# # Split of the second gelu's totals into two PSUM banks and two DVE stages, with the front-bank schedule of a block step shifted

A Trainium2 kernel in raw Bass, reviewed for correctness before it was run.

## The reference

~~~python
import numpy as np
import jax
import jax.numpy as jnp
def _softmax(x, axis=-1):
    return jax.nn.softmax(x, axis=axis)
def _gelu(x):
    return jax.nn.gelu(x, approximate=True)
def _silu(x):
    return jax.nn.silu(x)
def _sigmoid(x):
    return jax.nn.sigmoid(x)
def _layernorm(x, axis=-1, eps=1e-05):
    m = jnp.mean(x, axis=axis, keepdims=True)
    v = jnp.var(x, axis=axis, keepdims=True)
    return (x - m) / jnp.sqrt(v + eps)
def _scatter_add(tgt, idx, src, axis=0):
    return tgt.at[idx].add(src)
def _segment_sum(src, seg, n):
    return jax.ops.segment_sum(src, seg, n)
kernel_name = 'mk_seq_preln_d1_jaxref_r4_cb5bee'
def setup_inputs(seed: int=0):
    np.random.seed(seed)
    _w = jnp.asarray
    def _L0_attn_setup():
        import jax, jax.numpy as jnp
        import numpy as np
        H = 256
        F = 1024
        B, S = (4, 1024)
        EPS = 1e-05
        def _layernorm(x, scale, bias):
            mu = jnp.mean(x, axis=-1, keepdims=True)
            var = jnp.var(x, axis=-1, keepdims=True)
            return (x - mu) * jax.lax.rsqrt(var + EPS) * scale + bias
        key = jax.random.key(seed)
        ks = jax.random.split(key, 4)
        x = jax.random.normal(ks[0], (B, S, H), dtype=jnp.float32)
        W_ret = jax.random.normal(ks[1], (H, H), dtype=jnp.float32) * 0.02
        b_ret = jnp.zeros((H,), dtype=jnp.float32)
        ln1_scale = jnp.ones((H,), dtype=jnp.float32)
        ln1_bias = jnp.zeros((H,), dtype=jnp.float32)
        W1 = jax.random.normal(ks[2], (H, F), dtype=jnp.float32) * 0.02
        b1 = jnp.zeros((F,), dtype=jnp.float32)
        W2 = jax.random.normal(ks[3], (F, H), dtype=jnp.float32) * 0.02
        b2 = jnp.zeros((H,), dtype=jnp.float32)
        ln2_scale = jnp.ones((H,), dtype=jnp.float32)
        ln2_bias = jnp.zeros((H,), dtype=jnp.float32)
        return {'x': x, 'W_ret': W_ret, 'b_ret': b_ret, 'ln1_scale': ln1_scale, 'ln1_bias': ln1_bias, 'W1': W1, 'b1': b1, 'W2': W2, 'b2': b2, 'ln2_scale': ln2_scale, 'ln2_bias': ln2_bias}
    _L0_attn_in = _L0_attn_setup()
    def _L0_ffn_setup():
        import jax, jax.numpy as jnp
        import numpy as np
        EPS = 1e-06
        LN_EPS = 1e-05
        def _absmean_core(W):
            gamma = jnp.mean(jnp.abs(W)) + EPS
            Ws = W / gamma
            Wq = jnp.sign(Ws) * jnp.minimum(jnp.round(jnp.abs(Ws)), 1.0)
            return (Wq, gamma)
        @jax.custom_vjp
        def absmean(W):
            return _absmean_core(W)[0]
        def _absmean_fwd(W):
            Wq, gamma = _absmean_core(W)
            return (Wq, gamma)
        def _absmean_bwd(gamma, g):
            return (g / gamma,)
        absmean.defvjp(_absmean_fwd, _absmean_bwd)
        def layernorm(x, w, b, eps=LN_EPS):
            mu = jnp.mean(x, axis=-1, keepdims=True)
            var = jnp.mean((x - mu) ** 2, axis=-1, keepdims=True)
            return (x - mu) * jax.lax.rsqrt(var + eps) * w + b
        key = jax.random.key(seed)
        k1, k2, k3 = jax.random.split(key, 3)
        d, h = (256, 1024)
        B, T = (8, 512)
        return {'x': jax.random.normal(k1, (B, T, d), jnp.float32), 'W_fc': jax.random.normal(k2, (h, d), jnp.float32), 'ln_w': jnp.ones((h,), jnp.float32), 'ln_b': jnp.zeros((h,), jnp.float32), 'W_proj': jax.random.normal(k3, (d, h), jnp.float32)}
    _L0_ffn_in = _L0_ffn_setup()
    _d = {'L0_attn_x': _L0_attn_in['x'], 'L0_attn_W_ret': _L0_attn_in['W_ret'], 'L0_attn_b_ret': _L0_attn_in['b_ret'], 'L0_attn_ln1_scale': _L0_attn_in['ln1_scale'], 'L0_attn_ln1_bias': _L0_attn_in['ln1_bias'], 'L0_attn_W1': _L0_attn_in['W1'], 'L0_attn_b1': _L0_attn_in['b1'], 'L0_attn_W2': _L0_attn_in['W2'], 'L0_attn_b2': _L0_attn_in['b2'], 'L0_attn_ln2_scale': _L0_attn_in['ln2_scale'], 'L0_attn_ln2_bias': _L0_attn_in['ln2_bias'], 'L0_ffn_W_fc': _L0_ffn_in['W_fc'], 'L0_ffn_ln_w': _L0_ffn_in['ln_w'], 'L0_ffn_ln_b': _L0_ffn_in['ln_b'], 'L0_ffn_W_proj': _L0_ffn_in['W_proj']}
    _x0 = _d['L0_attn_x']
    _d['L0_attn_x'] = jax.random.normal(jax.random.fold_in(jax.random.key(seed), 1), (16, 1024, 256), dtype=_x0.dtype)
    del _x0
    return _d
def reference(L0_attn_x, L0_attn_W_ret, L0_attn_b_ret, L0_attn_ln1_scale, L0_attn_ln1_bias, L0_attn_W1, L0_attn_b1, L0_attn_W2, L0_attn_b2, L0_attn_ln2_scale, L0_attn_ln2_bias, L0_ffn_W_fc, L0_ffn_ln_w, L0_ffn_ln_b, L0_ffn_W_proj):
    def _L0_attn_ref(x, W_ret, b_ret, ln1_scale, ln1_bias, W1, b1, W2, b2, ln2_scale, ln2_bias):
        import jax, jax.numpy as jnp
        import numpy as np
        H = 256
        F = 1024
        B, S = (4, 1024)
        EPS = 1e-05
        def _layernorm(x, scale, bias):
            mu = jnp.mean(x, axis=-1, keepdims=True)
            var = jnp.var(x, axis=-1, keepdims=True)
            return (x - mu) * jax.lax.rsqrt(var + EPS) * scale + bias
        sig = jax.nn.sigmoid(jnp.einsum('bsh,hk->bsk', x, W_ret) + b_ret)
        def ema_step(carry, s_t):
            xi = 0.5 * s_t + 0.5 * carry
            return (xi, xi)
        _, ret = jax.lax.scan(ema_step, jnp.zeros((x.shape[0], x.shape[2]), x.dtype), jnp.transpose(sig, (1, 0, 2)))
        retention_output = jnp.transpose(ret, (1, 0, 2))
        h = _layernorm(x + retention_output, ln1_scale, ln1_bias)
        ffn = jnp.einsum('bsf,fh->bsh', jax.nn.gelu(jnp.einsum('bsh,hf->bsf', h, W1) + b1), W2) + b2
        out = _layernorm(h + ffn, ln2_scale, ln2_bias)
        return out
    def _L0_ffn_ref(x, W_fc, ln_w, ln_b, W_proj):
        import jax, jax.numpy as jnp
        import numpy as np
        EPS = 1e-06
        LN_EPS = 1e-05
        def _absmean_core(W):
            gamma = jnp.mean(jnp.abs(W)) + EPS
            Ws = W / gamma
            Wq = jnp.sign(Ws) * jnp.minimum(jnp.round(jnp.abs(Ws)), 1.0)
            return (Wq, gamma)
        @jax.custom_vjp
        def absmean(W):
            return _absmean_core(W)[0]
        def _absmean_fwd(W):
            Wq, gamma = _absmean_core(W)
            return (Wq, gamma)
        def _absmean_bwd(gamma, g):
            return (g / gamma,)
        absmean.defvjp(_absmean_fwd, _absmean_bwd)
        def layernorm(x, w, b, eps=LN_EPS):
            mu = jnp.mean(x, axis=-1, keepdims=True)
            var = jnp.mean((x - mu) ** 2, axis=-1, keepdims=True)
            return (x - mu) * jax.lax.rsqrt(var + eps) * w + b
        h = jnp.einsum('btd,hd->bth', x, absmean(W_fc))
        h = jax.nn.gelu(h, approximate=False)
        h = layernorm(h, ln_w, ln_b)
        return jnp.einsum('bth,dh->btd', h, absmean(W_proj))
    x = L0_attn_x
    x = x + _L0_attn_ref(_layernorm(x, axis=-1), L0_attn_W_ret, L0_attn_b_ret, L0_attn_ln1_scale, L0_attn_ln1_bias, L0_attn_W1, L0_attn_b1, L0_attn_W2, L0_attn_b2, L0_attn_ln2_scale, L0_attn_ln2_bias)
    x = x + _L0_ffn_ref(_layernorm(x, axis=-1), L0_ffn_W_fc, L0_ffn_ln_w, L0_ffn_ln_b, L0_ffn_W_proj)
    return x
_drawn_inputs = setup_inputs
def setup_inputs(seed=0):
    import zlib
    import numpy as np
    out = dict(_drawn_inputs(seed))
    spreads = {'L0_attn_b_ret': (0.0, 0.589),
     'L0_attn_ln1_scale': (1.0, 0.2),
     'L0_attn_ln1_bias': (0.0, 0.1),
     'L0_attn_b1': (0.0, 0.368),
     'L0_attn_b2': (0.0, 0.1),
     'L0_attn_ln2_scale': (1.0, 0.2),
     'L0_attn_ln2_bias': (0.0, 0.1),
     'L0_ffn_ln_w': (1.0, 0.2),
     'L0_ffn_ln_b': (0.0, 0.1)}
    factors = {}
    for name, (base, spread) in spreads.items():
        noise = np.random.default_rng([zlib.crc32(name.encode()), seed]).standard_normal(out[name].shape)
        drawn = base * np.exp(spread * noise) if base else spread * noise
        out[name] = jnp.asarray(drawn.astype(out[name].dtype))
    for name, factor in factors.items():
        out[name] = (out[name] * factor).astype(out[name].dtype)
    return out
~~~

## The kernel before

This version passed the check below.

Parts that the change does not touch are left out, as marked.

~~~python
from contextlib import ExitStack
import concourse.bass as bass
from concourse import mybir
F32 = mybir.dt.float32
F16 = mybir.dt.float16
U32 = mybir.dt.uint32
ALU = mybir.AluOpType
ACT = mybir.ActivationFunctionType
AX_X = mybir.AxisListType.X
P = 128
H = 256
F = 1024
KC = H // P
FC = F // P
TILES = 4
TOK = TILES * P
HALF = 512
NG = 4
LAG = 2
LAG2 = 3
EARLY1 = 1
EARLY = 2
SQ = 3
NORM_SCALE = 2.0 ** 10
PART_SCALE = 2.0 ** 14
GATE_SCALE = 2.0 ** 6
EPS = 1e-5
# ... lines 28 to 37 left out
def preln_retention_ffn_ternary_kernel(nc, x, W_ret, b_ret, ln1_scale, ln1_bias, W1, b1, W2, b2,
                                       ln2_scale, ln2_bias, W_fc, ln_w, ln_b, W_proj, out):
    B, S, _ = x.shape
    BLOCKS = B * S // TOK
# ... lines 42 to 44 left out
    with ExitStack() as ctx:
        def sb(name, shape, dt=F32):
            return ctx.enter_context(nc.sbuf_tensor(name, shape, dt))
        def sem(name):
            return ctx.enter_context(nc.semaphore(name))
# ... lines 50 to 94 left out
        LN = ("x", "h", "z", "1")
# ... lines 96 to 102 left out
        acc = [ctx.enter_context(nc.psum_tensor(f"acc{j}", [P, 2, H], F32)) for j in range(2)]
        ring = [ctx.enter_context(nc.psum_tensor(f"ring{j}", [P, HALF], F32)) for j in range(NG)]
        front = [ctx.enter_context(nc.psum_tensor(f"front{j}", [P, HALF], F32)) for j in range(2)]
# ... lines 106 to 129 left out
        block = ctx.enter_context(nc.Block())
        def steps(engine, step, first, between=None):
            for k in range(-2, first):
                if k == 1 and between:
# ... lines 134 to 146 left out
        def runs(k, middle, shift):
            return middle or 0 <= k.offset + shift < BLOCKS
        def add_chunk(engine, b, n, c, src, slots, done, added):
            engine.wait_ge(done, b.value(FC, c + 1))
            if c > 1:
                engine.wait_ge(added, b.value(FC - 1, c - 1))
            engine.tensor_tensor(g_sum[:, n], src[:, 0] if c == 1 else g_sum[:, n], src[:, c % slots], ALU.add)\
                .then_inc(added, 1)
        def half_pairs(b):
            return b.pair + b.offset // 2
        @block.sync
        def _(sp):
# ... lines 159 to 161 left out
            load(Step(0, 0))
            for dst, src in ((w1_raw, W1), (w2_raw, W2), (wret_raw, W_ret)):
                sp.dma_start(dst[:], src.rearrange("(c p) d -> p c d", p=P)).then_inc(w_loaded, 16)
            load(Step(0, 1))
            for dst, src in ((wfc_raw, W_fc), (wproj_raw, W_proj)):
                sp.dma_start(dst[:], src.rearrange("(c p) d -> p c d", p=P)).then_inc(q_loaded, 16)
            def step(k, middle=False):
                if runs(k, middle, 3) and runs(k, middle, 1):
# ... lines 170 to 178 left out
            with sp.Fori(0, (BLOCKS - 3 - 3) // 2) as pair:
                step(Step(pair, 3), middle=True)
                step(Step(pair, 4), middle=True)
            for k in range(BLOCKS - 3, BLOCKS + 2):
                step(Step(0, k))
# ... lines 184 to 186 left out
        def _(pool):
            pool.memset(ident[:], 0.0).then_inc(pool_setup, 1)
            pool.memset(ones[:], 1.0).then_inc(pool_setup, 1)
            pool.memset(halves[:], 0.5).then_inc(pool_setup, 1)
            pool.memset(expo[:], -0.5).then_inc(pool_setup, 1)
# ... lines 192 to 194 left out
            pool.wait_ge(dve_setup, PEAKS)
            pool.partition_all_reduce(peak_all[:], peak[:], P, bass.bass_isa.ReduceOp.max)\
                .then_inc(pool_setup, 1)
            pool.wait_ge(dve_setup, SCALES)
            def inverse_root(n, b):
                pool.wait_ge(st_ready[n], b.value(1, 1))
                pool.tensor_tensor(rstd[n][:], var_eps[n][:], expo[:], ALU.pow).then_inc(rs_done[n], 1)
                wait_alone(pool, pool_setup, 6, rs_done[n], b.value(1, 1))
            def normalise(dst, src, n, done):
                for t in range(TILES):
                    last = pool.tensor_scalar(dst[:, t], src[:, t], neg_mean[n][:, t:t + 1],
                                              rstd[n][:, t:t + 1], ALU.add, ALU.mult)
                last.then_inc(done, 1)
            def over_tiles(row):
                return row[:, None, :].to_broadcast([P, TILES, H])
            def step(k, middle=False):
                if runs(k, middle, -2):
                    b = k.shift(-2)
                    inverse_root("g", b)
                    pool.tensor_scalar(g_back[:], rstd["g"][:], gate_back[:, 0:1], None, ALU.mult)\
                        .then_inc(gback_ready, 1)
                if runs(k, middle, -1):
# ... lines 217 to 220 left out
                    if not middle and b.offset == 0:
                        pool.wait_ge(dve_setup, SETUP_END)
                    pool.tensor_tensor(x1[:, b.parity], x1[:, b.parity], over_tiles(bp_row), ALU.add)\
                        .then_inc(x1b_ready, 1)
                if runs(k, middle, 1):
                    b = k.shift(1)
                    if not middle and b.offset == 0:
                        pool.wait_ge(x_loaded[0], 16)
                    pool.tensor_tensor(x_bias[:, b.parity], x_in[:, b.parity], over_tiles(bias2_row), ALU.add)\
                        .then_inc(xbias_ready, 1)
                    inverse_root("h", b)
# ... lines 232 to 235 left out
                    pool.wait_ge(hmul_done, b.value(1, 1))
                    pool.tensor_tensor(h_res[:, b.parity], h_res[:, b.parity], over_tiles(hbias_row), ALU.add)\
                        .then_inc(hres_ready, 1)
                if runs(k, middle, 2):
                    b = k.shift(2)
                    inverse_root("x", b)
                    normalise(x0, x_in[:, b.parity], "x", x0_ready)
                if runs(k, middle, -1):
                    for c in range(1, FC):
                        add_chunk(pool, k.shift(-1), 1, c, square, SQ, squared, sq_added)
                if runs(k, middle, 0):
                    inverse_root("z", k)
# ... lines 248 to 251 left out
                    pool.wait_ge(zmul_done, k.value(1, 1))
                    pool.tensor_tensor(x1[:, k.parity], x1[:, k.parity], x_bias[:, k.parity], ALU.add)\
                        .then_inc(x1_ready, 1)
            steps(pool, step, 2)
        @block.scalar
        def _(act):
            cols = ((s1_col, ln1_scale), (bias1_col, ln1_bias), (b1_col, b1), (lnw_col, ln_w), (lnb_col, ln_b),
                    (bret_col, b_ret))
            rows = ((s1_row, ln1_scale), (hbias_row, ln1_bias), (b2_row, b2), (s2_row, ln2_scale),
                    (bias2_row, ln2_bias))
            for dst, src in cols:
                with nc.allow_non_contiguous_dma("a few hundred elements, once"):
                    act.dma_start(dst[:], src.rearrange("(c p) -> p c", p=P)).then_inc(v_loaded, 16)
            for dst, src in rows:
                act.dma_start(dst[:], src.partition_broadcast(P)).then_inc(v_loaded, 16)
            act.wait_ge(w_loaded, 16 * 3)
            act.wait_ge(dve_setup, SCALES)
# ... lines 269 to 274 left out
            for n, raw in enumerate((wfc_raw, wproj_raw)):
                act.activation(scratch[n], raw[:].rearrange("p c d -> p (c d)"), ACT.Abs,
                               accum_out=abs_sum[:, n:n + 1]).then_inc(act_setup, 1)
            def high_parts(b, dst, transposed, done):
                for m in range(KC):
                    act.wait_ge(transposed, b.value(KC, m + 1))
                    act.activation(dst[:, m], front[m][:], ACT.Copy).then_inc(done, 1)
            def gelu_second(b, c):
                act.wait_ge(up2, b.value(FC, c + 1))
# ... lines 284 to 291 left out
            def step(k, middle=False):
                for c in range(FC):
                    if runs(k, middle, 0):
                        gelu_and_high(k, c)
                    if c == X0T_AT and runs(k, middle, 1):
                        high_parts(k.shift(1), x0T_hi, x0_transposed, x0_hi)
                    if c == GATES_AT and runs(k, middle, 1):
                        for m in range(KC):
                            act.wait_ge(gates_ready, k.shift(1).value(KC, m + 1))
                            act.activation(tanh[:, m], front[m][:], ACT.Tanh, bias=bret_col[:, m:m + 1],
                                           scale=ret_scale[:, 0:1]).then_inc(tanh_ready, 1)
                    if c == X2T_AT and runs(k, middle, -1):
                        high_parts(k.shift(-1), x2T_hi, x2_transposed, x2_hi)
                if runs(k, middle, -1):
                    gelu_second(k.shift(-1), 0)
                for c in range(FC):
                    if runs(k, middle, -1):
# ... lines 309 to 314 left out
                        if c >= SQ:
                            act.wait_ge(sq_added, b.value(FC - 1, max(c - SQ, 1)))
                        act.activation(square[:, c % SQ], g2[:, c], ACT.Square).then_inc(squared, 1)
                    if c == XHAT_AT and runs(k, middle, 1):
# ... lines 319 to 321 left out
        def _(dve):
            count = [0]
            def link(instruction):
                count[0] += 1
                instruction.then_inc(dve_setup, 1)
                dve.wait_ge(dve_setup, count[0])
            def largest(n, src):
                link(dve.tensor_reduce(out=peak[:, n:n + 1], in_=src, axis=AX_X, op=ALU.max,
                                       apply_absolute_value=True))
            dve.wait_ge(v_loaded, 16 * 11)
            dve.wait_ge(w_loaded, 16 * 3)
            link(dve.tensor_reduce(out=w1_peak[:], in_=w1_raw[:], axis=AX_X, op=ALU.max,
                                   apply_absolute_value=True))
            link(dve.tensor_tensor(w1_peak[:], w1_peak[:], s1_col[:], ALU.mult))
            dve.wait_ge(pe_setup, PE_BIAS)
            link(dve.tensor_tensor(b1_col[:], front[0][:, 0:FC], b1_col[:], ALU.add))
            for n, src in enumerate((wret_raw[:].rearrange("p c n -> p (c n)"), w1_peak[:],
                                     w2_raw.rearrange("p c n -> p (c n)"), lnw_col[:], b1_col[:])):
                largest(n, src)
            assert count[0] == PEAKS
            dve.wait_ge(pool_setup, 6)
            link(dve.scalar_tensor_tensor(peak_all[:, 4:5], peak_all[:, 1:2], float(H), peak_all[:, 4:5],
                                          ALU.mult, ALU.add))
            link(dve.tensor_scalar(peak_all[:], peak_all[:], 2.0 ** -60, None, ALU.max))
            link(dve.tensor_single_scalar(pow2[:].bitcast(U32), peak_all[:].bitcast(U32), 0x7F800000,
                                          ALU.bitwise_and))
            link(dve.reciprocal(ipow2[:], pow2[:]))
            link(dve.tensor_scalar(part_inv[:], ipow2[:], PART_SCALE, None, ALU.mult))
            link(dve.tensor_scalar(w1_inv[:], s1_col[:], part_inv[:, 1:2], None, ALU.mult))
            link(dve.tensor_scalar(ret_scale[:], pow2[:, 0:1], 0.5 / (NORM_SCALE * PART_SCALE), None, ALU.mult))
            link(dve.tensor_scalar(w1_scale[:], pow2[:, 1:2], 1.0 / (NORM_SCALE * PART_SCALE), None, ALU.mult))
            link(dve.tensor_scalar(w2_scale[:], pow2[:, 2:3], pow2[:, 4:5], None, ALU.mult))
            link(dve.tensor_scalar(w2_scale[:], w2_scale[:], PART_SCALE ** -2, None, ALU.mult))
            link(dve.tensor_scalar(gate_back[:], pow2[:, 3:4], 1.0 / GATE_SCALE, None, ALU.mult))
            link(dve.tensor_scalar(gate_col[:], lnw_col[:], ipow2[:, 3:4], GATE_SCALE, ALU.mult, ALU.mult))
            link(dve.tensor_scalar(bret_col[:], bret_col[:], 0.5, None, ALU.mult))
            link(dve.tensor_scalar(s1_row[:], s1_row[:], 1.0 / NORM_SCALE, None, ALU.mult))
            link(dve.tensor_tensor(hbias_row[:], hbias_row[:], b2_row[:], ALU.add))
            assert count[0] == SCALES
            dve.wait_ge(act_setup, 1)
            link(dve.scalar_tensor_tensor(wret_lo[:], wret_raw[:], part_inv[:, 0:1], wret_hi[:],
                                          ALU.mult, ALU.subtract))
            for kc in range(KC):
                dve.wait_ge(act_setup, 2 + kc)
                link(dve.scalar_tensor_tensor(w1_lo[:, kc], w1_raw[:, kc], w1_inv[:, kc:kc + 1], w1_hi[:, kc],
                                              ALU.mult, ALU.subtract))
            dve.wait_ge(act_setup, 2 + KC)
            link(dve.scalar_tensor_tensor(w2_lo[:], w2_raw, part_inv[:, 2:3], w2_hi[:], ALU.mult, ALU.subtract))
            assert count[0] == PARTS
            def ternary():
                dve.wait_ge(pe_setup, PE_SUMS)
                link(dve.tensor_scalar(thr[:], ring[0][:, 0:2], 0.5 / (H * F), 0.5e-6, ALU.mult, ALU.add))
                link(dve.tensor_scalar(nthr[:], thr[:], -1.0, None, ALU.mult))
                for n, raw in enumerate((wfc_raw, wproj_raw)):
                    flat = raw[:].rearrange("p c d -> p (c d)")
                    link(dve.tensor_scalar(scratch[n], flat, nthr[:, n:n + 1], None, ALU.is_lt))
                    link(dve.scalar_tensor_tensor(flat, flat, thr[:, n:n + 1], scratch[n],
                                                  ALU.is_gt, ALU.subtract))
                assert count[0] == TERNARY
                for c in range(FC):
                    link(dve.tensor_scalar(lhs_bc[0][:, c], ones[:], gate_col[:, c:c + 1], None, ALU.mult))
                    link(dve.tensor_scalar(lhs_bc[1][:, c], ones[:], lnb_col[:, c:c + 1], None, ALU.mult))
                assert count[0] == TERNARY + 2 * FC
            def ternary_back():
# ... lines 386 to 394 left out
                dve.wait_ge(pe_setup, PE_ROWS)
                link(dve.tensor_copy(cs_row[:], acc[0][:, 0]))
                link(dve.tensor_copy(bp_row[:], acc[1][:, 0]))
                assert count[0] == SETUP_END
            def statistics(n, b, src, var_scale, eps):
                for t in range(TILES):
                    last = dve.bn_stats(bn[n][:, t], src[:, t])
                last.then_inc(bn_done[n], 1)
                wait_alone(dve, dve_setup, PARTS, bn_done[n], b.value(1, 1))
                for t in range(TILES):
                    last = dve.bn_aggr(mv[n][:, t], bn[n][:, t])
                last.then_inc(mv_done[n], 1)
                dve.wait_ge(mv_done[n], b.value(1, 1))
                dve.tensor_scalar(neg_mean[n][:], mv[n][:, :, 0], -1.0, None, ALU.mult)
                dve.tensor_scalar(var_eps[n][:], mv[n][:, :, 1], var_scale, eps, ALU.mult, ALU.add)\
                    .then_inc(st_ready[n], 1)
            def low_parts(b, dst_hi, dst_lo, hi_done, lo_done):
                for m in range(KC):
                    dve.wait_ge(hi_done, b.value(KC, m + 1))
                    dve.tensor_tensor(dst_lo[:, m], front[m][:], dst_hi[:, m], ALU.subtract).then_inc(lo_done, 1)
            def finish(b, middle):
                dve.wait_ge(g_totals, b.value(1, 1))
                dve.tensor_scalar(neg_mean_g[:], front[0][:, 0:TILES], -1.0 / F, None, ALU.mult).then_inc(g_means, 1)
                dve.tensor_scalar(mean_sq[:], front[0][:, TILES:2 * TILES], 1.0 / F, EPS, ALU.mult, ALU.add)\
                    .then_inc(g_means, 1)
                dve.wait_ge(g_means, b.value(3, 1))
                dve.tensor_tensor(mean2[:], neg_mean_g[:], neg_mean_g[:], ALU.mult).then_inc(g_means, 1)
                dve.wait_ge(g_means, b.value(3, 3))
                dve.tensor_tensor(mean2[:], mean_sq[:], mean2[:], ALU.subtract).then_inc(g_diff, 1)
                dve.wait_ge(g_diff, b.value(1, 1))
                dve.tensor_scalar(var_eps["g"][:], mean2[:], EPS, None, ALU.max).then_inc(st_ready["g"], 1)
                if middle or b.offset >= 2:
                    dve.wait_ge(y_stored[b.parity], half_pairs(b) * 16)
                dve.wait_ge(down2, b.value(1, 1))
                for t in range(TILES):
                    last = dve.scalar_tensor_tensor(y[:, b.parity, t], cs_row[:], neg_mean_g[:, t:t + 1],
                                                    acc[t // 2][:, t % 2], ALU.mult, ALU.add)
                last.then_inc(centred, 1)
            def finish_out(b):
                dve.wait_ge(gback_ready, b.value(1, 1))
                dve.wait_ge(x1b_ready, b.value(1, 1))
                dve.wait_ge(centred, b.value(1, 1))
                for t in range(TILES):
                    last = dve.scalar_tensor_tensor(y[:, b.parity, t], y[:, b.parity, t], g_back[:, t:t + 1],
                                                    x1[:, b.parity, t], ALU.mult, ALU.add)
                last.then_inc(y_ready, 1)
            def step(k, middle=False):
                if runs(k, middle, -2):
                    finish(k.shift(-2), middle)
                for c in range(FC):
                    if runs(k, middle, 0):
                        dve.wait_ge(g1_hi, k.value(FC, c + 1))
                        dve.scalar_tensor_tensor(g1T_lo[:, c], ring[c % NG][:], part_inv[:, 4:5], g1T_hi[:, c],
                                                 ALU.mult, ALU.subtract).then_inc(g1_lo, 1)
                    if c == FINISH_AT and runs(k, middle, -2):
                        finish_out(k.shift(-2))
                    if c == X0T_AT and runs(k, middle, 1):
                        low_parts(k.shift(1), x0T_hi, x0T_lo, x0_hi, x0_lo)
                    if c == GATES_AT and runs(k, middle, 1):
                        b = k.shift(1)
                        for m in range(KC):
                            dve.wait_ge(tanh_ready, b.value(KC, m + 1))
                            first = b.parity == 0
                            dve.tensor_tensor_scan(ret[:, b.parity, m], halves[:], tanh[:, m],
                                                   -2.0 if first else ret[:, 0, m, TOK - 1:TOK],
                                                   ALU.mult, ALU.add).then_inc(scan_ready, 1)
                    if c == STAT1_AT and runs(k, middle, -1):
                        b = k.shift(-1)
                        dve.wait_ge(x1_ready, b.value(1, 1))
                        statistics("1", b, x1[:, b.parity], NORM_SCALE ** -2, EPS * NORM_SCALE ** -2)
                    if c == RET_AT and runs(k, middle, 1):
                        b = k.shift(1)
                        for j in range(2):
                            dve.wait_ge(ret_back, b.value(2, j + 1))
                            dve.scalar_tensor_tensor(hs[:, 2 * j:2 * j + 2].rearrange("p t d -> p (t d)"),
                                                     front[j][:], NORM_SCALE / 4,
                                                     x0[:, 2 * j:2 * j + 2].rearrange("p t d -> p (t d)"),
                                                     ALU.mult, ALU.add).then_inc(hs_ready, 1)
                        dve.wait_ge(hs_ready, b.value(2, 2))
                        statistics("h", b, hs, NORM_SCALE ** -2, EPS)
                    if c == X2T_AT and runs(k, middle, -1):
                        low_parts(k.shift(-1), x2T_hi, x2T_lo, x2_hi, x2_lo)
                    if c == STATX_AT and runs(k, middle, 2):
                        b = k.shift(2)
                        dve.wait_ge(x_loaded[b.parity], half_pairs(b) * 16 + 16)
                        statistics("x", b, x_in[:, b.parity], NORM_SCALE ** -2, EPS * NORM_SCALE ** -2)
                if runs(k, middle, 0):
                    dve.wait_ge(down1, k.value(1, 1))
                    dve.wait_ge(hres_ready, k.value(1, 1))
                    for j in range(2):
                        dve.scalar_tensor_tensor(z[:, 2 * j:2 * j + 2], acc[j][:], w2_scale[:, 0:1],
                                                 h_res[:, k.parity, 2 * j:2 * j + 2], ALU.mult, ALU.add)\
                            .then_inc(z_ready, 1)
                for c in range(FC):
                    if runs(k, middle, -1):
                        b = k.shift(-1)
                        if c > 0:
                            add_chunk(dve, b, 0, c, g2, FC, gelu2, g_added)
                        dve.wait_ge(g2_hi, b.value(FC, c + 1))
                        dve.scalar_tensor_tensor(g2T_lo[:, c], g2[:, c], gate_col[:, c:c + 1],
                                                 g2T_hi[:, c], ALU.mult, ALU.subtract).then_inc(g2_lo, 1)
                    if c == XHAT_AT and runs(k, middle, 1):
                        low_parts(k.shift(1), xhT_hi, xhT_lo, xh_hi, xh_lo)
                    if c == STATZ_AT and runs(k, middle, 0):
                        dve.wait_ge(z_ready, k.value(2, 2))
                        statistics("z", k, z, 1.0, EPS)
                if not middle and k.offset == -1:
                    ternary()
            steps(dve, step, 4, ternary_back)
        @block.tensor
        def _(pe):
            def transposes(src, done):
                for m in range(KC):
                    for t in range(TILES):
                        last = pe.transpose(front[m][:, t * P:(t + 1) * P], src[:, t, m * P:(m + 1) * P], ident[:])
                    last.then_inc(done, 1)
            pe.wait_ge(w_loaded, 16 * 3)
            pe.wait_ge(v_loaded, 16 * 11)
            pe.wait_ge(pool_setup, 5)
            for c in range(FC):
                for kc in range(KC):
                    last = pe.matmul(front[0][:, c:c + 1], w1_raw[:, kc, c * P:(c + 1) * P], bias1_col[:, kc:kc + 1],
                                     start=(kc == 0), stop=(kc == KC - 1))
            last.then_inc(pe_setup, 1)
            pe.wait_ge(act_setup, 2 + KC + 2)
            pe.matmul(ring[0][:, 0:2], ones[:], abs_sum[:], start=True, stop=True).then_inc(pe_setup, 1)
            pe.wait_ge(dve_setup, PARTS)
            def ternary():
                pe.wait_ge(dve_setup, TERNARY)
                for kc in range(KC):
                    for c0 in (0, 4):
                        for c in range(c0, c0 + 4):
                            last = pe.transpose(ring[2 * kc + c0 // 4][:, (c - c0) * P:(c - c0 + 1) * P],
                                                wfc_raw[:, c, kc * P:(kc + 1) * P], ident[:])
                        last.then_inc(pe_setup, 1)
                for n in range(4):
                    pe.wait_ge(dve_setup, TERNARY + 2 * FC + n + 1)
                    for c in (2 * n, 2 * n + 1):
                        for kc in range(KC):
                            last = pe.transpose(ring[n][:, ((c % 2) * KC + kc) * P:((c % 2) * KC + kc + 1) * P],
                                                wproj_raw[:, kc, c * P:(c + 1) * P], ident[:])
                    last.then_inc(pe_setup, 1)
                pe.wait_ge(dve_setup, BACK)
                pe.wait_ge(z_ready, 2)
                for n in range(2):
                    for c in range(FC):
                        last = pe.matmul(acc[n][:, 0], lhs_bc[n][:, c], qproj_f[:, c],
                                         start=(c == 0), stop=(c == FC - 1))
                last.then_inc(pe_setup, 1)
                pe.wait_ge(dve_setup, SETUP_END)
            def products(dst, parts, first=True, last=True, **kw):
                for n, (lhsT, rhs) in enumerate(parts):
                    mm = pe.matmul(dst, lhsT, rhs, start=first and n == 0, stop=last and n == len(parts) - 1, **kw)
                return mm
            def up_first(k, c):
                cols = slice(c * P, (c + 1) * P)
                products(ring[c % NG][:], [
                    p for kc in range(KC) for p in ((w1_hi[:, kc, cols], xhT_hi[:, kc]),
                                                    (w1_hi[:, kc, cols], xhT_lo[:, kc]),
                                                    (w1_lo[:, kc, cols], xhT_hi[:, kc]))]).then_inc(up1, 1)
            def down_first(k, c):
                pe.wait_ge(g1_lo, k.value(FC, c + 1))
                for t in range(TILES):
                    cols = slice(t * P, (t + 1) * P)
                    mm = products(acc[t // 2][:, t % 2], ((g1T_hi[:, c, cols], w2_hi[:, c]),
                                                          (g1T_hi[:, c, cols], w2_lo[:, c]),
                                                          (g1T_lo[:, c, cols], w2_hi[:, c])),
                                  first=c == 0 and t % 2 == 0, last=c == FC - 1, skip_group_check=True)
                if c == FC - 1:
                    mm.then_inc(down1, 1)
            def up_second(b, c):
                if c >= NG:
                    pe.wait_ge(gelu2, b.value(FC, c - NG + 1))
                products(ring[c % NG][:], [
                    (qfc[:, kc, c * P:(c + 1) * P], part[:, kc])
                    for kc in range(KC) for part in (x2T_hi, x2T_lo)]).then_inc(up2, 1)
            def totals(b):
                pe.wait_ge(g_added, b.value(FC - 1, FC - 1))
                pe.wait_ge(sq_added, b.value(FC - 1, FC - 1))
                for n in range(2):
                    for t in range(TILES):
                        last = pe.matmul(front[0][:, n * TILES + t:n * TILES + t + 1], g_sum[:, n, t * P:(t + 1) * P],
                                         ones[:, 0:1], start=n == 0 and t == 0, stop=True, skip_group_check=True)
                last.then_inc(g_totals, 1)
            def down_second(b, c):
                pe.wait_ge(g2_lo, b.value(FC, c + 1))
                for t in range(TILES):
                    cols = slice(t * P, (t + 1) * P)
                    mm = products(acc[t // 2][:, t % 2], ((g2T_hi[:, c, cols], qproj[:, c]),
                                                          (g2T_lo[:, c, cols], qproj[:, c])),
                                  first=c == 0 and t % 2 == 0, last=c == FC - 1, skip_group_check=True)
                if c == FC - 1:
                    mm.then_inc(down2, 1)
            def starts_early(k, middle):
                return middle or k.offset > 1
            def step(k, middle=False):
                if runs(k, middle, 0) and not starts_early(k, middle):
                    pe.wait_ge(xh_lo, k.value(KC, KC))
                if not middle and k.offset == 0:
                    pe.wait_ge(dve_setup, PARTS + 1)
                for c in range(FC + LAG):
                    if c < FC and runs(k, middle, 0) and not (c < EARLY1 and starts_early(k, middle)):
                        up_first(k, c)
                    if c >= LAG and runs(k, middle, 0):
                        if c == LAG and (middle or k.offset >= 2):
                            pe.wait_ge(centred, k.shift(-2).value(1, 1))
                        down_first(k, c - LAG)
                    if c == TOTALS_AT and runs(k, middle, -2):
                        totals(k.shift(-2))
                    if c == X0T_AT and runs(k, middle, 1):
                        if runs(k, middle, -2):
                            pe.wait_ge(g_means, k.shift(-2).value(3, 2))
                        pe.wait_ge(x0_ready, k.shift(1).value(1, 1))
                        transposes(x0, x0_transposed)
                    if c == GATES_AT and runs(k, middle, 1):
                        pe.wait_ge(x0_lo, k.shift(1).value(KC, KC))
                        for m in range(KC):
                            cols = slice(m * P, (m + 1) * P)
                            products(front[m][:], [
                                p for kc in range(KC) for p in ((wret_hi[:, kc, cols], x0T_hi[:, kc]),
                                                                (wret_hi[:, kc, cols], x0T_lo[:, kc]),
                                                                (wret_lo[:, kc, cols], x0T_hi[:, kc]))])\
                                .then_inc(gates_ready, 1)
                    if c == RET_AT and runs(k, middle, 1):
                        b = k.shift(1)
                        pe.wait_ge(scan_ready, b.value(KC, KC))
                        for t in range(TILES):
                            for m in range(KC):
                                mm = pe.transpose(front[t // 2][:, (t % 2) * H + m * P:(t % 2) * H + (m + 1) * P],
                                                  ret[:, b.parity, m, t * P:(t + 1) * P], ident[:])
                            if t % 2:
                                mm.then_inc(ret_back, 1)
                    if c == X2T_AT and runs(k, middle, -1):
                        if runs(k, middle, 1):
                            pe.wait_ge(hs_ready, k.shift(1).value(2, 2))
# ... lines 630 to 632 left out
                    if 0 <= ahead < EARLY and runs(k, middle, -1):
                        if ahead == 0:
                            pe.wait_ge(x2_lo, k.shift(-1).value(KC, KC))
                        up_second(k.shift(-1), ahead)
                for c in range(EARLY, FC + LAG2):
                    if runs(k, middle, -1):
                        if c < FC:
                            up_second(k.shift(-1), c)
                        if c >= LAG2:
                            if c == LAG2 and runs(k, middle, 0):
                                pe.wait_ge(z_ready, k.value(2, 2))
                            ahead = c - (FC + LAG2 - 1 - EARLY1)
                            if 0 <= ahead < EARLY1 and runs(k, middle, 1) and starts_early(k.shift(1), middle):
                                if ahead == 0:
                                    pe.wait_ge(xh_lo, k.shift(1).value(KC, KC))
                                up_first(k.shift(1), ahead)
                            down_second(k.shift(-1), c - LAG2)
                    if c == XHAT_AT and runs(k, middle, 1):
                        pe.wait_ge(xhat_ready, k.shift(1).value(1, 1))
                        transposes(xhat, xh_transposed)
            steps(pe, step, 2, ternary)
X0T_AT, GATES_AT, STAT1_AT, RET_AT, X2T_AT = 1,3,2,5,6
TOTALS_AT = 1
FINISH_AT, STATX_AT = 3,4
XHAT_AT, STATZ_AT = 2,7
PEAKS = 3 + 5
SCALES = PEAKS + 15
PARTS = SCALES + 2 + KC
TERNARY = PARTS + 6
BACK = TERNARY + 2 * FC + 4 + 8
SETUP_END = BACK + 2
PE_BIAS = 1
PE_SUMS = 2
PE_ROWS = PE_SUMS + 8 + 1
_INS = ["L0_attn_x", "L0_attn_W_ret", "L0_attn_b_ret", "L0_attn_ln1_scale", "L0_attn_ln1_bias", "L0_attn_W1",
        "L0_attn_b1", "L0_attn_W2", "L0_attn_b2", "L0_attn_ln2_scale", "L0_attn_ln2_bias", "L0_ffn_W_fc",
        "L0_ffn_ln_w", "L0_ffn_ln_b", "L0_ffn_W_proj"]
_OUTS = [((16, 1024, 256), "float32")]
def kernel(**inputs):
    import numpy as _np
    import concourse.bacc as _bacc
    from concourse import mybir as _mybir
    from concourse.bass_utils import run_bass_kernel_spmd as _run
    nc = _bacc.Bacc("TRN2", target_bir_lowering=False, num_devices=1)
    arrays, args = {}, []
    for name in _INS:
        a = _np.ascontiguousarray(inputs[name])
        arrays[f"in_{name}_dram"] = a
        args.append(nc.dram_tensor(f"in_{name}_dram", a.shape, _mybir.dt.from_np(a.dtype), kind="ExternalInput").ap())
    for i, (shape, dtype) in enumerate(_OUTS):
        dt = _mybir.dt.from_np(_np.dtype(dtype))
        args.append(nc.dram_tensor(f"out_{i}_dram", shape, dt, kind="ExternalOutput").ap())
# ... lines 685 to 689 left out
~~~

## The change

The sum and the sum of squares of the second gelu used to be reduced together into `front[0]`, so the vector engine could not centre `y` until both were ready. The change gives each total its own bank and its own `g_totals` increment. `finish` then needs only the mean, and the variance chain moves to `variance_g` inside the chunk loop. The transposes, gates, retention and second-transposes slots move one chunk later to make room, and the x0 transposes wait bank by bank for the totals to be read.

~~~diff
--- before.py
+++ after.py
@@ -412,25 +412,27 @@
                 for m in range(KC):
                     dve.wait_ge(hi_done, b.value(KC, m + 1))
                     dve.tensor_tensor(dst_lo[:, m], front[m][:], dst_hi[:, m], ALU.subtract).then_inc(lo_done, 1)
             def finish(b, middle):
-                dve.wait_ge(g_totals, b.value(1, 1))
+                dve.wait_ge(g_totals, b.value(2, 1))
                 dve.tensor_scalar(neg_mean_g[:], front[0][:, 0:TILES], -1.0 / F, None, ALU.mult).then_inc(g_means, 1)
-                dve.tensor_scalar(mean_sq[:], front[0][:, TILES:2 * TILES], 1.0 / F, EPS, ALU.mult, ALU.add)\
+                dve.wait_ge(g_means, b.value(3, 1))
+                if middle or b.offset >= 2:
+                    dve.wait_ge(y_stored[b.parity], half_pairs(b) * 16)
+                dve.wait_ge(down2, b.value(1, 1))
+                for t in range(TILES):
+                    last = dve.scalar_tensor_tensor(y[:, b.parity, t], cs_row[:], neg_mean_g[:, t:t + 1],
+                                                    acc[t // 2][:, t % 2], ALU.mult, ALU.add)
+                last.then_inc(centred, 1)
+            def variance_g(b):
+                dve.wait_ge(g_totals, b.value(2, 2))
+                dve.tensor_scalar(mean_sq[:], front[1][:, 0:TILES], 1.0 / F, EPS, ALU.mult, ALU.add)\
                     .then_inc(g_means, 1)
-                dve.wait_ge(g_means, b.value(3, 1))
                 dve.tensor_tensor(mean2[:], neg_mean_g[:], neg_mean_g[:], ALU.mult).then_inc(g_means, 1)
                 dve.wait_ge(g_means, b.value(3, 3))
                 dve.tensor_tensor(mean2[:], mean_sq[:], mean2[:], ALU.subtract).then_inc(g_diff, 1)
                 dve.wait_ge(g_diff, b.value(1, 1))
                 dve.tensor_scalar(var_eps["g"][:], mean2[:], EPS, None, ALU.max).then_inc(st_ready["g"], 1)
-                if middle or b.offset >= 2:
-                    dve.wait_ge(y_stored[b.parity], half_pairs(b) * 16)
-                dve.wait_ge(down2, b.value(1, 1))
-                for t in range(TILES):
-                    last = dve.scalar_tensor_tensor(y[:, b.parity, t], cs_row[:], neg_mean_g[:, t:t + 1],
-                                                    acc[t // 2][:, t % 2], ALU.mult, ALU.add)
-                last.then_inc(centred, 1)
             def finish_out(b):
                 dve.wait_ge(gback_ready, b.value(1, 1))
                 dve.wait_ge(x1b_ready, b.value(1, 1))
                 dve.wait_ge(centred, b.value(1, 1))
@@ -445,8 +447,10 @@
                     if runs(k, middle, 0):
                         dve.wait_ge(g1_hi, k.value(FC, c + 1))
                         dve.scalar_tensor_tensor(g1T_lo[:, c], ring[c % NG][:], part_inv[:, 4:5], g1T_hi[:, c],
                                                  ALU.mult, ALU.subtract).then_inc(g1_lo, 1)
+                    if c == TOTALS_AT[1] - 1 and runs(k, middle, -2):
+                        variance_g(k.shift(-2))
                     if c == FINISH_AT and runs(k, middle, -2):
                         finish_out(k.shift(-2))
                     if c == X0T_AT and runs(k, middle, 1):
                         low_parts(k.shift(1), x0T_hi, x0T_lo, x0_hi, x0_lo)
@@ -502,10 +506,12 @@
                     ternary()
             steps(dve, step, 4, ternary_back)
         @block.tensor
         def _(pe):
-            def transposes(src, done):
+            def transposes(src, done, totals_of=None):
                 for m in range(KC):
+                    if totals_of:
+                        pe.wait_ge(g_means, totals_of.value(3, m + 1))
                     for t in range(TILES):
                         last = pe.transpose(front[m][:, t * P:(t + 1) * P], src[:, t, m * P:(m + 1) * P], ident[:])
                     last.then_inc(done, 1)
             pe.wait_ge(w_loaded, 16 * 3)
@@ -567,15 +573,13 @@
                     pe.wait_ge(gelu2, b.value(FC, c - NG + 1))
                 products(ring[c % NG][:], [
                     (qfc[:, kc, c * P:(c + 1) * P], part[:, kc])
                     for kc in range(KC) for part in (x2T_hi, x2T_lo)]).then_inc(up2, 1)
-            def totals(b):
-                pe.wait_ge(g_added, b.value(FC - 1, FC - 1))
-                pe.wait_ge(sq_added, b.value(FC - 1, FC - 1))
-                for n in range(2):
-                    for t in range(TILES):
-                        last = pe.matmul(front[0][:, n * TILES + t:n * TILES + t + 1], g_sum[:, n, t * P:(t + 1) * P],
-                                         ones[:, 0:1], start=n == 0 and t == 0, stop=True, skip_group_check=True)
+            def totals(b, n):
+                pe.wait_ge((g_added, sq_added)[n], b.value(FC - 1, FC - 1))
+                for t in range(TILES):
+                    last = pe.matmul(front[n][:, t:t + 1], g_sum[:, n, t * P:(t + 1) * P],
+                                     ones[:, 0:1], start=t == 0, stop=True, skip_group_check=True)
                 last.then_inc(g_totals, 1)
             def down_second(b, c):
                 pe.wait_ge(g2_lo, b.value(FC, c + 1))
                 for t in range(TILES):
@@ -598,15 +602,13 @@
                     if c >= LAG and runs(k, middle, 0):
                         if c == LAG and (middle or k.offset >= 2):
                             pe.wait_ge(centred, k.shift(-2).value(1, 1))
                         down_first(k, c - LAG)
-                    if c == TOTALS_AT and runs(k, middle, -2):
-                        totals(k.shift(-2))
+                    if c in TOTALS_AT and runs(k, middle, -2):
+                        totals(k.shift(-2), TOTALS_AT.index(c))
                     if c == X0T_AT and runs(k, middle, 1):
-                        if runs(k, middle, -2):
-                            pe.wait_ge(g_means, k.shift(-2).value(3, 2))
                         pe.wait_ge(x0_ready, k.shift(1).value(1, 1))
-                        transposes(x0, x0_transposed)
+                        transposes(x0, x0_transposed, k.shift(-2) if runs(k, middle, -2) else None)
                     if c == GATES_AT and runs(k, middle, 1):
                         pe.wait_ge(x0_lo, k.shift(1).value(KC, KC))
                         for m in range(KC):
                             cols = slice(m * P, (m + 1) * P)
@@ -650,10 +652,10 @@
                     if c == XHAT_AT and runs(k, middle, 1):
                         pe.wait_ge(xhat_ready, k.shift(1).value(1, 1))
                         transposes(xhat, xh_transposed)
             steps(pe, step, 2, ternary)
-X0T_AT, GATES_AT, STAT1_AT, RET_AT, X2T_AT = 1,3,2,5,6
-TOTALS_AT = 1
+X0T_AT, GATES_AT, STAT1_AT, RET_AT, X2T_AT = 2,4,2,6,7
+TOTALS_AT = (1, 2)
 FINISH_AT, STATX_AT = 3,4
 XHAT_AT, STATZ_AT = 2,7
 PEAKS = 3 + 5
 SCALES = PEAKS + 15
~~~

## The check

The check is the build for the chip, then a run in the instruction-level simulator with its race detector on. The run must end, and the outputs must be finite and agree with the reference within bounds. The ways it can end:

A. it passes
B. a data race: two accesses to the same memory (SBUF, PSUM or DRAM) that nothing orders, a PSUM bank conflict among them
C. a semaphore race: a wait that different increments can meet, or an increment or clear that is not ordered with a wait and can change what the wait sees
D. deadlock or hang: instructions wait on each other for ever, whether the build finds the cycle, the simulator stops, or the run times out
E. NaN or inf turns up in an output or on the way
F. wrong values: finite, but they differ from the reference by more than the check allows
G. a read of memory that was never written or still holds another tile's data, or an access out of bounds
H. the build refuses the kernel: no space, an operand or instruction that the hardware rules do not allow, or a check of the builder such as low-precision accumulation
I. the chip stops the program with an error

## The review, before the run

**`front[0]` and `front[1]`, the riskiest area.** In step k, PE writes totals(k-2, 0) to `front[0]` at c=1 and totals(k-2, 1) to `front[1]` at c=2.
- Before that, both banks held the xhat transposes. PE has already waited `xh_lo` to `value(KC, KC)` for block k, which covers both banks.
- DVE reads `front[0]` in `finish` (`g_means` 3b+1) and `front[1]` in `variance_g` (3b+2).
- The x0 transposes wait `g_means` at `totals_of.value(3, m + 1)`: 3b+1 before bank 0 and 3b+2 before bank 1. These match the two reads exactly.

**Tail steps.** From k = BLOCKS-1 on, x0 does not run, so these waits vanish, and the next front writer is the x2 transposes at c=7. Their input needs `statistics("1")`, which DVE issues at c=2, after `variance_g` at c=1 has waited `g_means` 3b+3. The reads come first. The x2 input wait is in omitted lines but was needed before too.

**PSUM written bits.** Each total starts its own bank with `start=t == 0`. The other three columns find clear bits and overwrite, as the Trainium skill's PSUM page describes. DVE reads only columns 0 to 3, all written.

**Counts.** `g_totals` rises by two per block, and the waits are `value(2, 1)` and `value(2, 2)`. `g_means` still rises by three, in DVE order: mean, mean square, squared mean. `finish` waits 3b+1 before using `neg_mean_g` as a scalar, and that wait also covers the later `mean2` product. `value(3, 3)` covers both inputs of the subtraction.

**`g_sum`.** DVE rewrites half 0 in the second loop, after `finish` saw 2b+1. Pool rewrites half 1 only after `inverse_root("g")`, whose `st_ready` follows the 2b+2 wait. Each `totals` call waits only for the half it reads, through `(g_added, sq_added)[n]`.

**Deadlock, the place that deserves the least trust.** DVE blocks at c=1 in `variance_g` until PE reaches c=2.
- There PE needs `centred`, given by `finish` before the loop, and `g1_lo` for chunk 0, given by DVE at c=0.
- It also needs `sq_added` for block k-2, finished in Pool's step k-1. None of these lies behind `variance_g`.
- PE then stops before bank 1 for 3b+2. `variance_g` gives it once `g1T_lo[1]` is done, and `up_first(k, 1)` was issued at c=1.
- DVE's `finish_out` at c=3 needs Pool's `g_back`, which needs `variance_g` at c=1.

**Shifted slots.** PE, ACT and DVE share the constants.
- Gates at c=4 need `x0_lo` from DVE c=2.
- Retention at c=6 needs the scan at c=4.
- x2 at c=7 needs `hs_ready` from c=6.
- `up_second` waits `x2_lo`. Its first early chunk should fall at c=7, after the x2 transposes in code order. The line defining `ahead` is omitted.
- DVE's relative order of low parts, STAT1, finish_out, scan, STATX and RET is unchanged. Pool overwrites `x0` only after `st_ready["h"]`, which follows DVE's last read.

**Ring and acc.** `up_first(k, c)` for c ≥ 4 still follows `down_first(k, c-3)`, which waited for the release of that ring bank. `acc` is guarded by `centred` at c == LAG. In step BLOCKS, `g2_lo` guards it, and DVE gives that after `finish_out`.

**Small points.**
- `variance_g` sits outside the `runs(k, middle, 0)` condition, so the last two steps run it.
- `if totals_of:` tests a step object, which is true unless its omitted class defines otherwise.
- The xhat and x2 calls keep the default `None`.
- The arithmetic is unchanged, so values should match the earlier version.

Chances: A 93%, B 2%, C 1%, D 2%, E 0.3%, F 0.8%, G 0.4%, H 0.4%, I 0.1%.

Forecast: A.

## The result

The version passed the check.

## An earlier try

An earlier version of this change failed with a data race:

~~~text
PsumBankConflict: PSUM bank conflict (core 0): DVE READ(front1) and the earlier PE WRITE(front1) both use PSUM bank 7, partitions 0-31, and nothing orders them: the earlier instruction is PE instruction #9297 and engine DVE is only synchronized with PE instructions through #9293. Two engines may not access one 2048-byte PSUM bank within the same 32-partition quadrant at the same time, reads included and whether or not their bytes overlap (here partitions 0-127 on PE and 0-127 on DVE): the bank is one single-ported RAM per partition and the hardware does not arbitrate. On trn2 the NEFF runs to completion and NRT reports TRAINIUM_NC_ERROR_TYPE_PSUM_COLLISION (NRT_EXEC_COMPLETED_WITH_ERR, code 1004), a colliding read can return corrupted data and a colliding Activation or DVE write is mostly dropped; measured for every pairing of a PE write, an Activation read or write and a DVE read or write in one block, clean across quadrants and across banks. Order the two with a semaphore wait, or put them on different banks. (neuron-cc's scheduler fences such pairs, in a pass concourse does not run; Tile serializes the accesses to each PSUM bank.)
[cut]
~~~

From that version to this one:

~~~diff
--- before.py
+++ after.py
@@ -408,30 +408,30 @@
                 dve.tensor_scalar(neg_mean[n][:], mv[n][:, :, 0], -1.0, None, ALU.mult)
                 dve.tensor_scalar(var_eps[n][:], mv[n][:, :, 1], var_scale, eps, ALU.mult, ALU.add)\
                     .then_inc(st_ready[n], 1)
             def low_parts(b, dst_hi, dst_lo, hi_done, lo_done):
                 for m in range(KC):
                     dve.wait_ge(hi_done, b.value(KC, m + 1))
                     dve.tensor_tensor(dst_lo[:, m], front[m][:], dst_hi[:, m], ALU.subtract).then_inc(lo_done, 1)
             def finish(b, middle):
                 dve.wait_ge(g_totals, b.value(2, 1))
-                dve.tensor_scalar(neg_mean_g[:], front[1][:, 0:TILES], -1.0 / F, None, ALU.mult).then_inc(g_means, 1)
+                dve.tensor_scalar(neg_mean_g[:], front[0][:, 0:TILES], -1.0 / F, None, ALU.mult).then_inc(g_means, 1)
                 dve.wait_ge(g_means, b.value(3, 1))
                 if middle or b.offset >= 2:
                     dve.wait_ge(y_stored[b.parity], half_pairs(b) * 16)
                 dve.wait_ge(down2, b.value(1, 1))
                 for t in range(TILES):
                     last = dve.scalar_tensor_tensor(y[:, b.parity, t], cs_row[:], neg_mean_g[:, t:t + 1],
                                                     acc[t // 2][:, t % 2], ALU.mult, ALU.add)
                 last.then_inc(centred, 1)
             def variance_g(b):
                 dve.wait_ge(g_totals, b.value(2, 2))
-                dve.tensor_scalar(mean_sq[:], front[1][:, TILES:2 * TILES], 1.0 / F, EPS, ALU.mult, ALU.add)\
+                dve.tensor_scalar(mean_sq[:], front[1][:, 0:TILES], 1.0 / F, EPS, ALU.mult, ALU.add)\
                     .then_inc(g_means, 1)
                 dve.tensor_tensor(mean2[:], neg_mean_g[:], neg_mean_g[:], ALU.mult).then_inc(g_means, 1)
                 dve.wait_ge(g_means, b.value(3, 3))
                 dve.tensor_tensor(mean2[:], mean_sq[:], mean2[:], ALU.subtract).then_inc(g_diff, 1)
                 dve.wait_ge(g_diff, b.value(1, 1))
                 dve.tensor_scalar(var_eps["g"][:], mean2[:], EPS, None, ALU.max).then_inc(st_ready["g"], 1)
             def finish_out(b):
                 dve.wait_ge(gback_ready, b.value(1, 1))
                 dve.wait_ge(x1b_ready, b.value(1, 1))
@@ -503,20 +503,20 @@
                         dve.wait_ge(z_ready, k.value(2, 2))
                         statistics("z", k, z, 1.0, EPS)
                 if not middle and k.offset == -1:
                     ternary()
             steps(dve, step, 4, ternary_back)
         @block.tensor
         def _(pe):
             def transposes(src, done, totals_of=None):
                 for m in range(KC):
-                    if m == 1 and totals_of:
-                        pe.wait_ge(g_means, totals_of.value(3, 2))
+                    if totals_of:
+                        pe.wait_ge(g_means, totals_of.value(3, m + 1))
                     for t in range(TILES):
                         last = pe.transpose(front[m][:, t * P:(t + 1) * P], src[:, t, m * P:(m + 1) * P], ident[:])
                     last.then_inc(done, 1)
             pe.wait_ge(w_loaded, 16 * 3)
             pe.wait_ge(v_loaded, 16 * 11)
             pe.wait_ge(pool_setup, 5)
             for c in range(FC):
                 for kc in range(KC):
                     last = pe.matmul(front[0][:, c:c + 1], w1_raw[:, kc, c * P:(c + 1) * P], bias1_col[:, kc:kc + 1],
@@ -571,20 +571,20 @@
             def up_second(b, c):
                 if c >= NG:
                     pe.wait_ge(gelu2, b.value(FC, c - NG + 1))
                 products(ring[c % NG][:], [
                     (qfc[:, kc, c * P:(c + 1) * P], part[:, kc])
                     for kc in range(KC) for part in (x2T_hi, x2T_lo)]).then_inc(up2, 1)
             def totals(b, n):
                 pe.wait_ge((g_added, sq_added)[n], b.value(FC - 1, FC - 1))
                 for t in range(TILES):
-                    last = pe.matmul(front[1][:, n * TILES + t:n * TILES + t + 1], g_sum[:, n, t * P:(t + 1) * P],
-                                     ones[:, 0:1], start=n == 0 and t == 0, stop=True, skip_group_check=True)
+                    last = pe.matmul(front[n][:, t:t + 1], g_sum[:, n, t * P:(t + 1) * P],
+                                     ones[:, 0:1], start=t == 0, stop=True, skip_group_check=True)
                 last.then_inc(g_totals, 1)
             def down_second(b, c):
                 pe.wait_ge(g2_lo, b.value(FC, c + 1))
                 for t in range(TILES):
                     cols = slice(t * P, (t + 1) * P)
                     mm = products(acc[t // 2][:, t % 2], ((g2T_hi[:, c, cols], qproj[:, c]),
                                                           (g2T_lo[:, c, cols], qproj[:, c])),
                                   first=c == 0 and t % 2 == 0, last=c == FC - 1, skip_group_check=True)
                 if c == FC - 1:
~~~

## Which parts matter

Each of these was run through the same check:

- the change without its part at lines 416 to 425 (from `dve.wait_ge(g_totals, b.value(1, 1))`) of the kernel before: failed with a data race ("PsumBankConflict: PSUM bank conflict (core 0): DVE READ(front1) and the earlier PE WRITE(front1) both use PSUM bank 7, partitions 0-31, and nothing orders them: the earlier instruction is PE instruction #611 and engine DVE is only synchronized with PE instructions through #603. Two engines may not access one 2048-byte PSUM bank within the same 32-partition quadrant at the same time, reads included and whether or not their bytes overlap (here partitions 0-127 on PE and 0-127 on DVE): the bank is one single-ported RAM per partition and the hardware does no")

## Why

**Where the totals meet their readers.** PE writes `front[0]` and `front[1]` with the two totals, and DVE reads each bank once. `dve.wait_ge(g_totals, b.value(2, 1))` puts the mean read after the first total. `dve.wait_ge(g_totals, b.value(2, 2))` puts the mean-square read after the second.

**Why one bank each.** The earlier try put both totals in `front[1]`. DVE read the first total after the odd `g_totals` count, while PE could already be writing the second into the same bank.

In a step that also runs `down_first`, PE executes `pe.wait_ge(centred, k.shift(-2).value(1, 1))` at c == LAG, before the second `totals` call in code order. `centred` follows DVE's read, so the shared bank was covered there. In steps BLOCKS and BLOCKS + 1, `runs(k, middle, 0)` is false, that wait vanishes, and the two `totals` calls follow each other directly.

The message fits those steps: DVE synchronized through #9293, conflicting write #9297, a gap of four, the number of matmuls in one `totals` call. With `front[n]` the unordered pair lies in different banks.

**The reuse for x0.** `pe.wait_ge(g_means, totals_of.value(3, m + 1))` holds the transposes into bank m until 3b+1 or 3b+2. For bank 1 that works because the second increment of `g_means` is the read of `front[1]` itself.

The run without lines 416 to 425 bears on this. The likely reading is that the old start of `finish` stayed while `variance_g` was still added. `finish` then raises `g_means` three times before `variance_g` reads `front[1]`, so the wait for bank 1 passes too early.

The numbers agree: DVE is synchronized through #603 and the conflicting PE write is #611. At c = 2 the second `totals` is followed directly by four transposes into `front[0]` and four into `front[1]`, eight instructions. Counted that way, #611 is the last transpose into `front[1]`.

The bank 0 wait adds little. Whenever x0 and totals share a step, the `centred` wait at c == LAG already precedes the transposes. Bank 1 needs its own wait.

**Why the variance left `finish`.** On PE, c = 2 runs in this order: wait for `centred`, `down_first(k, 0)` with its wait for `g1_lo`, then the second `totals`. On DVE, `finish` comes before the chunk loop.

- Had the mean-square wait stayed ahead of the centring, DVE would wait for `g_totals` 2b+2 while PE waited for `centred`, a deadlock (not run).
- Had it followed the centring but stayed before the loop, PE would wait for `g1_lo` of chunk 0, which DVE gives at c = 0 (not run).
- `if c == TOTALS_AT[1] - 1 and runs(k, middle, -2):` places it after the low parts of chunks 0 and 1, so PE can reach the second total.

**Numbers.** The first matmul into each bank has `start=t == 0`. The Trainium skill's PSUM page says this clears the written-bits of the whole bank. The other three columns therefore overwrite, and DVE reads only columns 0 to 3.

**Not settled.** The exact text of the run with a part left out is inferred. No run isolates the bank 0 wait, the `start` flag or the shifted slot constants.

## On a chip

The pass shows semaphore order and values in the simulator; it does not show that centring `y` earlier saves time on a chip. The Trainium skill's PSUM page says a bank collision on trn2 raises an error and can corrupt reads, so these orderings matter there as well, but nothing shown is a run on a chip.

## The review in hindsight

The forecast was right. The deciding step was matching waits to reads for each bank: "3b+1 before bank 0 and 3b+2 before bank 1. These match the two reads exactly." The run with lines 416 to 425 left out fits the failure of exactly that match. The deadlock paragraph also names the right holders, `centred` and `g1_lo` of chunk 0, and shows that neither lies behind `variance_g`.

One statement is too broad: "Before that, both banks held the xhat transposes." In steps BLOCKS and BLOCKS + 1 no xhat transposes have run since the step before last or longer, so the previous contents are the x2 transposes. Their release is `pe.wait_ge(x2_lo, k.shift(-1).value(KC, KC))`, issued later in the step that wrote them, so the conclusion stands.

The tail paragraph looks only at the next front writer. It does not note that the `centred` wait between the two `totals` calls is also missing in steps BLOCKS and BLOCKS + 1, which is where the earlier try most likely collided. Separate banks close that case.

## What to carry to other kernels

When one reduction into a PSUM bank is split into two that are read at different times, check that the second write cannot meet the first read in the same bank, even at other columns. Check the last steps separately, because a wait that belongs to another stage may be skipped there. When a bank's release is a count on a shared semaphore, confirm that the increment that reaches this count comes from the last read of that bank or is ordered after it; extra or earlier increments can make the wait pass too soon.
